# A change to a kernel

A Trainium2 kernel in Tile for eight cores. Each change is traced through the code before it is run; then its result is given, and at the end why.

## The inputs

From the reference program:

~~~python
kernel_name = 'mk_prb_d1_jaxref_r8_314585'
~~~

The reference program's inputs, by name, type and shape, before any split over the cores:

~~~text
L0_attn_x: bfloat16 [4, 1024, 256]
L0_attn_W_kvd: bfloat16 [256, 64]
L0_attn_b_kvd: bfloat16 [64]
L0_attn_W_ku: bfloat16 [64, 2048]
L0_attn_b_ku: bfloat16 [2048]
L0_attn_W_vu: bfloat16 [64, 2048]
L0_attn_b_vu: bfloat16 [2048]
L0_attn_W_kr: bfloat16 [64, 1024]
L0_attn_b_kr: bfloat16 [1024]
L0_attn_W_qd: bfloat16 [256, 192]
L0_attn_b_qd: bfloat16 [192]
L0_attn_W_qu: bfloat16 [192, 2048]
L0_attn_b_qu: bfloat16 [2048]
L0_attn_W_qr: bfloat16 [192, 1024]
L0_attn_b_qr: bfloat16 [1024]
L0_attn_W_o: bfloat16 [2048, 256]
L0_attn_b_o: bfloat16 [256]
L0_ffn_weight: bfloat16 [256, 256]
L0_ffn_bias: bfloat16 [256]
~~~

## The kernel

This version passes the check below. Lines that stand in the diff are not repeated here, as marked.

~~~python
import numpy as np
import concourse.bass as bass
import concourse.tile as tile
from concourse import mybir
F32 = mybir.dt.float32
F16 = mybir.dt.float16
BF = mybir.dt.bfloat16
I32 = mybir.dt.int32
ACT = mybir.ActivationFunctionType
ALU = mybir.AluOpType
AX = mybir.AxisListType
PSUM = bass.MemoryType.PSUM
ALL = [list(range(8))]
def input_shard_spec():
    hb = "hbm"
    return {
        "L0_attn_x": (("core_a", "core_b"), None, None),
        "L0_attn_W_ku": (None, hb),
        "L0_attn_b_ku": (hb,),
        "L0_attn_W_vu": (None, hb),
        "L0_attn_b_vu": (hb,),
        "L0_attn_W_kr": (None, hb),
        "L0_attn_b_kr": (hb,),
        "L0_attn_W_qu": (None, hb),
        "L0_attn_b_qu": (hb,),
        "L0_attn_W_qr": (None, hb),
        "L0_attn_b_qr": (hb,),
        "L0_attn_W_o": (hb, None),
    }
def _tables():
    inv = 1.0 / 10000.0 ** (np.arange(0, 64, 2) / 64.0)
    ang = inv[:, None] * np.arange(1024)[None, :]
    c, s = np.cos(ang), np.sin(ang)
    cos = np.concatenate([c, c, c, c], 0).astype(np.float16)
    sin = np.concatenate([-s, s, -s, s], 0).astype(np.float16)
    return np.stack([cos, sin], 1)
def kernel(tc, ins, outs):
    nc = tc.nc
    g = lambda n: ins["L0_attn_" + n]
    out = outs[0]
    sc = float(1.0 / np.sqrt(192.0))
    ET = mybir.EngineType
    tabs_d = nc.inline_tensor(_tables(), name="ropetab")
    eye = np.eye(128, dtype=np.float16)
    idp_d = nc.inline_tensor(np.stack([eye, eye[np.arange(128) ^ 32]], 1), name="idp")
    with (
        tc.tile_pool(name="cst", bufs=1) as cst,
        tc.tile_pool(name="wrk", bufs=2) as wrk,
# ... lines 49 to 59 stand in the diff
        wcat = cst.tile([128, 2, 256], BF, name="wcat")
        wkv = cst.tile([128, 1024], BF, name="wkv")
        wqua = cst.tile([128, 1024], BF, name="wqua")
        wqub = cst.tile([64, 1024], BF, name="wqub")
        brow = cst.tile([26, 128], BF, name="brow")
        wq1 = cst.tile([128, 512], BF, name="wq1")
        wq2 = cst.tile([128, 512], BF, name="wq2")
        wkr = cst.tile([128, 512], BF, name="wkr")
        tabs = cst.tile([128, 2, 1024], F16, name="tabs")
        wo = cst.tile([128, 8, 256], BF, name="wo")
        wf = cst.tile([128, 2, 256], BF, name="wf")
        bo = cst.tile([128, 2, 256], BF, name="bo")
        row = lambda ap, p=128: ap.rearrange("(t p) -> t p", p=p)
        S_.dma_start(xt[0][:, 0:2, :], xr[:, 0:2, :])
        A_.dma_start(xt[0][:, 2:4, :], xr[:, 2:4, :])
        A_.dma_start(idp[:], idp_d[:, :, :])
        A_.preload_act_table(ACT.Sqrt)
        S_.dma_start(wqua[:], g("W_qu")[0:128, :])
        S_.dma_start(wkv[0:64, :], g("W_ku")[:, :])
        S_.dma_start(wkv[64:128, :], g("W_vu")[:, :])
        S_.dma_start(wcat[:, :, 0:192], g("W_qd").rearrange("(k p) c -> p k c", p=128))
        S_.dma_start(wcat[:, :, 192:256], g("W_kvd").rearrange("(k p) c -> p k c", p=128))
        S_.dma_start(wqub[:], g("W_qu")[128:192, :])
        G_.dma_start(brow[16:17, :], row(g("b_qd")[0:128]))
        G_.dma_start(brow[17:18, 0:64], row(g("b_qd")[128:192], 64))
        G_.dma_start(brow[17:18, 64:128], row(g("b_kvd"), 64))
        G_.dma_start(brow[0:8, :], row(g("b_qu")))
        G_.dma_start(brow[8:12, :], row(g("b_qr")))
        G_.dma_start(brow[12:16, :], row(g("b_kr")))
        G_.dma_start(brow[18:26, :], row(g("b_vu")))
        S_.dma_start(wkr[64:128, :], g("W_kr")[:, :])
        S_.dma_start(wq1[:], g("W_qr")[0:128, :])
        S_.dma_start(wq2[0:64, :], g("W_qr")[128:192, :])
        S_.dma_start(tabs[:, :, 0:512], tabs_d[:, :, 0:512])
        S_.dma_start(xt[1][:], xr[:, 4:8, :])
        S_.dma_start(tabs[:, :, 512:1024], tabs_d[:, :, 512:1024])
        id16 = idp[:, 0, :]
        perm = idp[:, 1, :]
        idb = cst.tile([128, 128], BF, name="idb")
        cmask = cst.tile([128, 128], BF, name="cmask")
        mhalf = cst.tile([128, 4], F32, name="mhalf")
        a1 = cst.tile([128, 4, 2, 64], F16, name="a1")
        a2 = cst.tile([128, 4, 2, 64], F16, name="a2")
        xnT = [cst.tile([128, 2, 512], F16, name=f"xnT{h}") for h in range(2)]
        m0 = [cst.tile([128, 512], F16, name=f"m0_{h}") for h in range(2)]
        m1 = [cst.tile([128, 512], F16, name=f"m1_{h}") for h in range(2)]
        KQ = [cst.tile([128, 8, 2, 512], F16, name=f"KQ{h}") for h in range(2)]
        Vt = [cst.tile([128, 4, 65], F16, name=f"Vt{h}") for h in range(2)]
        bT = cst.tile([128, 26], F32, name="bT")
        bTh = cst.tile([128, 26], BF, name="bTh")
        bqr = cst.tile([128, 4], F32, name="bqr")
        wkvT = cst.tile([128, 8, 128], BF, name="wkvT")
        wquTa = cst.tile([128, 8, 128], BF, name="wquTa")
        wquTb = cst.tile([128, 8, 64], BF, name="wquTb")
        lb = cst.tile([128, 4], F32, name="lb")
        Mt = cst.tile([128, 4, 256], F16, name="Mt")
        bwT = cst.tile([128, 2, 256], F16, name="bwT")
        bsum = cst.tile([128, 256], F32, name="bsum")
        bias2 = cst.tile([128, 256], F32, name="bias2")
        xb = [cst.tile([128, 4, 256], F32, name=f"xb{h}") for h in range(2)]
        a1v = a1[:].rearrange("p t e k -> p t (e k)")
        a2v = a2[:].rearrange("p t e k -> p t (e k)")
        eps = cst.tile([128, 1], F32, name="eps")
        V_.memset(eps[:], 1e-5)
        V_.memset(mhalf[:], -0.5)
        V_.memset(wq2[64:128, :].bitcast(F32), 0.0)
        V_.memset(wkr[0:64, :].bitcast(F32), 0.0)
        V_.memset(a2[64:128].rearrange("p a b c -> p (a b c)").bitcast(F32), 0.0)
        V_.memset(cmask[:], 0.0)
        for h in range(2):
            V_.memset(Vt[h][:, :, 64:65], 1.0)
        class LN:
            def __init__(s, h):
                s.h = h
            def stats(s, lo, hi):
                if lo == 0:
                    s.st = wrk.tile([128, 4, 6], F32, name="st")
                for t in range(lo, hi):
                    V_.bn_stats(s.st[:, t, :], xt[s.h][:, t, :])
            def rstd(s):
                s.mv = wrk.tile([128, 4, 2], F32, name="mv")
                for t in range(4):
                    V_.bn_aggr(s.mv[:, t, :], s.st[:, t, :])
                ve = wrk.tile([128, 4], F32, name="ve")
                s.rs = wrk.tile([128, 4], F32, name="rs")
                if s.h == 0:
                    A_.activation(ve[:], s.mv[:, :, 1], ACT.Sqrt, bias=eps[:])
                    V_.reciprocal(s.rs[:], ve[:])
                    A_.preload_act_table(ACT.Exp)
                    return
                V_.tensor_scalar_add(ve[:], s.mv[:, :, 1], 1e-5)
                G_.tensor_tensor(s.rs[:], ve[:], mhalf[:], op=ALU.pow)
            def scale(s, eng):
                s.xn = wrk.tile([128, 4, 256], F16, name="xn")
                for t in range(4):
# ... lines 155 to 228 stand in the diff
                    T_.matmul(pw[:, j, :], perm, s.r[:, j, :], start=True, stop=True)
# ... lines 230 to 236 stand in the diff
                if direct:
                    V_.tensor_add(e, s.rc[0:64], s.w[0:64])
                    eng.tensor_add(o, s.rc[64:128], s.w[64:128])
                else:
                    ra = wrk.tile([128, 2, 512], F16, name="ra")
                    eng.tensor_add(ra[:], s.rc[:], s.w[:])
# ... lines 243 to 259 stand in the diff
        bwn = cst.tile([128, 2, 256], F16, name="bwn")
        def ffnw():
            al = cst.tile([128, 2], F32, name="al")
            V_.tensor_reduce(al[:], wf[:], axis=AX.X, op=ALU.add, apply_absolute_value=True)
            V_.tensor_scalar_mul(al[:], al[:], 1.0 / 512.0)
            V_.tensor_scalar(bwn[:], wf[:], 0.0, 2.0, op0=ALU.is_ge, op1=ALU.mult)
# ... lines 266 to 277 stand in the diff
        class Unit:
            def __init__(s, *parts):
                s.parts, s.nh, s.n, o = [], 0, 0, 0
                for i, heads in parts:
                    heads = list(heads)
                    nk = 128 * (i + 1)
                    st = 512 if i == 2 else nk
                    s.parts.append((i, heads, o, st, nk, s.nh, s.n))
                    o += st * len(heads)
                    s.nh += len(heads)
# ... lines 288 to 294 stand in the diff
                        q = KQ[hf][:, h, 1, ii * 128:(ii + 1) * 128]
                        for c in range(hf + 1):
                            n = min(512, nk - c * 512)
                            T_.matmul(s.S[:, o + c * 512:o + c * 512 + n], q, KQ[c][:, h, 0, 0:n],
                                      start=True, stop=(c != hf))
                        T_.matmul(s.S[:, o + i * 128:o + nk], idb[:], cmask[:], start=False, stop=True)
                        o += st
            def rowmax(s):
                s.nm = wrk.tile([128, 8], F32, name="nm", bufs=4)
                for i, heads, o, st, nk, e0, b0 in s.parts:
                    n = len(heads)
                    v = s.S[:, o:o + n * st].rearrange("p (e k) -> p e k", k=st)[:, :, 0:nk]
                    V_.tensor_reduce(s.nm[:, e0:e0 + n], v, axis=AX.X, op=ALU.max, negate=True)
            def exp(s):
                s.P = pp.tile([128, 8, 128], F16, name="P")
                for i, heads, o, st, nk, e0, b0 in s.parts:
                    for e in range(len(heads)):
# ... lines 312 to 320 stand in the diff
                        T_.transpose(Tp[:, b, :], s.P[:, b, :], id16)
            def copy(s):
                s.PT = pp.tile([128, 8, 128], F16, name="PT")
                for (Tp, lo, hi), f in zip(s.Tp, (V_.tensor_copy, A_.copy)):
                    f(s.PT[:, lo:hi, :], Tp[:, lo:hi, :])
            def pv(s, ctx, c0):
                for i, heads, o, st, nk, e0, b0 in s.parts:
                    for e in range(len(heads)):
                        for b in range(i + 1):
                            T_.matmul(ctx[:, c0, :], s.PT[:, b0 + b, :], Vt[b // 4][:, b % 4, :],
                                      start=(b == 0), stop=(b == i))
                        c0, b0 = c0 + 1, b0 + i + 1
        def norm(ctx, dsts):
            lo, hi = dsts[0][0], dsts[-1][1]
            rl = wrk.tile([128, 4], F32, name="rl", bufs=4)
            V_.reciprocal(rl[:, lo:hi], ctx[:, lo:hi, 64])
            def mul():
                for a, b, dst in dsts:
                    V_.tensor_mul(dst, ctx[:, a:b, 0:64],
                                  rl[:, a:b].unsqueeze(2).broadcast_to([128, b - a, 64]))
            return mul
# ... lines 342 to 373 stand in the diff
                i, cc = s.i, s.cc
                cc.wait_inc(cc.sems[i], 16, acquire=[every[i][:]])
                o = wrk.tile([128, 4, 256], BF, name="o")
                ev = every[i][:].rearrange("p (b e) c -> p b e c", e=2)
                dst = out[:, i * 128:(i + 1) * 128, :].rearrange("b p c -> p b c")
                for eng, q, lo, hi in ((V_, S_, 0, 2), (V_, A_, 2, 4)) if last else ((G_, S_, 0, 4),):
                    eng.tensor_add(o[:, lo:hi], ev[:, lo:hi, 0, :], ev[:, lo:hi, 1, :])
                    q.dma_start(dst[:, lo:hi], o[:, lo:hi])
        def body(cc):
            L0, L1 = LN(0), LN(1)
            L0.stats(0, 4)
            L0.rstd()
            V_.tensor_copy(idb[:], id16)
            G_.affine_select(cmask[:], cmask[:], pattern=[[-1, 128]], compare_op=ALU.is_ge,
                             fill=-1.0e9, base=0, channel_multiplier=1)
            G_.dma_start(wo[:], g("W_o").rearrange("(h d) c -> d h c", d=128))
            G_.dma_start(wf[:], ins["L0_ffn_weight"].rearrange("(t p) c -> p t c", p=128))
            G_.dma_start(bo[:, 0, :], g("b_o")[:].partition_broadcast(128))
            G_.dma_start(bo[:, 1, :], ins["L0_ffn_bias"][:].partition_broadcast(128))
            G_.tensor_add(bsum[:], bo[:, 0, :], bo[:, 1, :])
            def wtr(src, dst, n, p):
                p = p.bitcast(BF)[:, 0:8 * n].rearrange("p (h k) -> p h k", k=n)
                for h in range(8):
                    T_.transpose(p[:, h, :], src[:, h * 128:(h + 1) * 128], idb[0:n, 0:n])
                A_.copy(dst[:], p)
            L0.scale(V_)
# ... lines 400 to 415 stand in the diff
                T_.matmul(pa[0:64, 1, h // 2, 1 - h % 2, :], wquTb[:, h, :], wkvT[:, h, 0:64], start=True, stop=True)
            for h in range(8):
                e = 1 - h % 2
                T_.matmul(pl[e * 64:(e + 1) * 64, h // 2:h // 2 + 1], wkvT[:, h, 0:64], bTh[:, h:h + 1],
# ... lines 420 to 554 stand in the diff
~~~

## The check

Each version is built for the chip and then run in the instruction-level simulator with its race detector on. The run must end, and the outputs must be finite and agree with the reference within bounds. A version can fail by a data race, a semaphore race, a deadlock, NaN or inf, wrong values, a read of memory that it has not written, or a refusal by the build. The simulator fills memory that was never written with NaN and refuses most reads of bytes that still belong to an earlier tile. Tile gives a tile its slot at its first write; tiles of one tag take their slots in the order in which the code first writes them, while other ready work may be reordered; a deadlock over slots is found when the kernel is built.

## Change 1, to the kernel above

~~~diff
--- before.py
+++ after.py
@@ -49,11 +49,21 @@
         tc.tile_pool(name="pp", bufs=3) as pp,
         tc.tile_pool(name="psS", bufs=1, space=PSUM) as psS,
         tc.tile_pool(name="psT", bufs=1, space=PSUM) as psT,
-        tc.tile_pool(name="psM", bufs=2, space=PSUM) as psM,
+        tc.tile_pool(name="psM", bufs=1, space=PSUM) as psM,
         tc.tile_pool(name="psC", bufs=1, space=PSUM) as psC,
     ):
         S_, A_, V_, G_, T_ = nc.sync, nc.scalar, nc.vector, nc.gpsimd, nc.tensor
         SS = [psS.tile([128, 1024], F32, name=f"S{j}") for j in range(2)]
+        SS.append(psM.tile([128, 1024], F32, name="S2"))
+        cz = psC.tile([128, 512], F32, name="cz")
+        ring = [0]
+        def mb():
+            ring[0] ^= 1
+            return SS[2][:, ring[0] * 512:ring[0] * 512 + 512]
+        def v3(ap, k, dt=F32):
+            return ap.bitcast(dt).rearrange("p (b k) -> p b k", k=k)
+        def c4(n=4):
+            return v3(cz[:, 0:65 * n], 65)
         xr = g("x")[0].rearrange("(t p) c -> p t c", p=128)
         xt = [cst.tile([128, 4, 256], BF, name=f"xt{h}") for h in range(2)]
         idp = cst.tile([128, 2, 128], F16, name="idpt")
@@ -155,74 +165,69 @@
                     eng.tensor_scalar(s.xn[:, t, :], xt[s.h][:, t, :], s.mv[:, t, 0:1], s.rs[:, t:t + 1],
                                      op0=ALU.subtract, op1=ALU.mult)
             def tr(s):
-                px = psM.tile([128, 2, 512], F16, name="M")
+                px = v3(mb(), 512, F16)
                 for t in range(4):
                     for k in range(2):
                         T_.transpose(px[:, k, t * 128:(t + 1) * 128], s.xn[:, t, k * 128:(k + 1) * 128], id16)
-                V_.tensor_copy(xnT[s.h][:], px[:])
-        def proj(h, m, pool, nm):
-            pq = pool.tile([128, 512], F32, name=nm)
+                V_.tensor_copy(xnT[s.h][:], px)
+        def proj(h, m):
+            pq = mb()
             for k in range(2):
-                T_.matmul(pq[:], wcat[:, k, m * 128:(m + 1) * 128], xnT[h][:, k, :], start=(k == 0), stop=(k == 1))
-            def post():
-                if m == 0:
-                    A_.activation(m0[h][:], pq[:], ACT.Identity, bias=bT[:, 16:17])
-                    return
+                T_.matmul(pq, wcat[:, k, m * 128:(m + 1) * 128], xnT[h][:, k, :], start=(k == 0), stop=(k == 1))
+            if m == 1:
                 if h == 0:
-                    V_.tensor_scalar_add(m1[h][:], pq[:], bT[:, 17:18])
+                    V_.tensor_scalar_add(m1[h][:], pq, bT[:, 17:18])
                 else:
-                    A_.activation(m1[h][:], pq[:], ACT.Identity, bias=bT[:, 17:18])
+                    A_.activation(m1[h][:], pq, ACT.Identity, bias=bT[:, 17:18])
                 KTv = KQ[h][:, :, 0, :].rearrange("p (t e) s -> p t e s", e=2)
                 src = m1[h][64:128, :].unsqueeze(1).broadcast_to([64, 4, 512])
                 S_.dma_start(KTv[64:128, :, 0, :], src)
                 S_.dma_start(KTv[0:64, :, 1, :], src)
-            return post
-        def vals(h, pool, nm):
-            pv = pool.tile([128, 4, 128], F16, name=nm)
+            else:
+                A_.activation(m0[h][:], pq, ACT.Identity, bias=bT[:, 16:17])
+        def vals(h, b):
+            pv = v3(b[:, 0:256], 128, F16)
             for b in range(4):
                 T_.transpose(pv[:, b, :], m1[h][:, b * 128:(b + 1) * 128], id16)
-            return lambda: V_.tensor_copy(Vt[h][:, :, 0:64], pv[:, :, 64:128])
+            V_.tensor_copy(Vt[h][:, :, 0:64], pv[:, :, 64:128])
         class Prep:
             def __init__(s, h, t):
                 s.h, s.t = h, t
                 s.cs = slice(t * 128, (t + 1) * 128)
                 tb = tabs[:, :, h * 512:(h + 1) * 512].unsqueeze(2).broadcast_to([128, 2, 2, 512])
                 s.cos, s.sin = tb[:, 0], tb[:, 1]
-            def key(s, pool, nm):
+            def key(s):
                 s.r = wrk.tile([128, 2, 512], F16, name="raw", bufs=4)
-                p = pool.tile([128, 512], F32, name=nm)
-                T_.matmul(p[:], wkr[:, s.cs], m1[s.h][:], start=True, stop=True)
-                return lambda: A_.activation(s.r[:, 0, :], p[:], ACT.Identity, bias=bT[:, 12 + s.t:13 + s.t])
-            def qry(s, pool, nm, first=False):
-                p = pool.tile([128, 512], F32, name=nm)
-                T_.matmul(p[:], wq1[:, s.cs], m0[s.h][:], start=True, stop=False)
-                T_.matmul(p[:], wq2[:, s.cs], m1[s.h][:], start=False, stop=True)
+                p = mb()
+                T_.matmul(p, wkr[:, s.cs], m1[s.h][:], start=True, stop=True)
+                A_.activation(s.r[:, 0, :], p, ACT.Identity, bias=bT[:, 12 + s.t:13 + s.t])
+            def qry(s, first=False):
+                p = mb()
+                T_.matmul(p, wq1[:, s.cs], m0[s.h][:], start=True, stop=False)
+                T_.matmul(p, wq2[:, s.cs], m1[s.h][:], start=False, stop=True)
+                if first:
+                    V_.tensor_scalar(s.r[:, 1, :], p, sc, bqr[:, s.t:s.t + 1], op0=ALU.mult, op1=ALU.add)
+                else:
+                    A_.activation(s.r[:, 1, :], p, ACT.Identity, bias=bqr[:, s.t:s.t + 1], scale=sc)
                 s.w = wrk.tile([128, 2, 512], F16, name="sw", bufs=4)
                 s.rc = wrk.tile([128, 2, 512], F16, name="rc", bufs=4)
-                def post():
-                    if first:
-                        V_.tensor_scalar(s.r[:, 1, :], p[:], sc, bqr[:, s.t:s.t + 1], op0=ALU.mult, op1=ALU.add)
-                        return
-                    A_.activation(s.r[:, 1, :], p[:], ACT.Identity, bias=bqr[:, s.t:s.t + 1], scale=sc)
+                if not first:
                     for a, b in ((0, 32), (32, 0), (64, 96), (96, 64)):
                         S_.dma_start(s.w[a:a + 32], s.r[b:b + 32])
                     G_.tensor_mul(s.rc[:], s.r[:], s.cos)
-                return post
-            def lat(s, direct, pool, nm):
-                pl = pool.tile([128, 512], F32, name=nm)
-                T_.matmul(pl[:], a1v[:, s.t], m0[s.h][:], start=True, stop=False)
-                T_.matmul(pl[:], a2v[:, s.t], m1[s.h][:], start=False, stop=True)
+            def lat(s, direct):
+                pl = mb()
+                T_.matmul(pl, a1v[:, s.t], m0[s.h][:], start=True, stop=False)
+                T_.matmul(pl, a2v[:, s.t], m1[s.h][:], start=False, stop=True)
                 o, e = KQ[s.h][0:64, 2 * s.t + 1, 1, :], KQ[s.h][64:128, 2 * s.t, 1, :]
-                def post():
-                    if direct:
-                        A_.activation(e, pl[64:128], ACT.Identity, bias=lb[64:128, s.t:s.t + 1], scale=sc)
-                        A_.activation(o, pl[0:64], ACT.Identity, bias=lb[0:64, s.t:s.t + 1], scale=sc)
-                    else:
-                        tmp = wrk.tile([128, 512], F16, name="lat")
-                        A_.activation(tmp[:], pl[:], ACT.Identity, bias=lb[:, s.t:s.t + 1], scale=sc)
-                        S_.dma_start(o, tmp[0:64])
-                        S_.dma_start(e, tmp[64:128])
-                return post
+                if direct:
+                    A_.activation(e, pl[64:128], ACT.Identity, bias=lb[64:128, s.t:s.t + 1], scale=sc)
+                    A_.activation(o, pl[0:64], ACT.Identity, bias=lb[0:64, s.t:s.t + 1], scale=sc)
+                else:
+                    tmp = wrk.tile([128, 512], F16, name="lat")
+                    A_.activation(tmp[:], pl, ACT.Identity, bias=lb[:, s.t:s.t + 1], scale=sc)
+                    S_.dma_start(o, tmp[0:64])
+                    S_.dma_start(e, tmp[64:128])
             def fast(s):
                 pw = SS[1][:].rearrange("p (j k) -> p j k", j=2)
                 for j in range(2):
@@ -230,7 +235,7 @@
                 V_.tensor_mul(s.rc[:], s.r[:], s.cos)
                 V_.tensor_mul(s.w[:], pw, s.sin)
             def rope(s, direct, eng):
-                eng.tensor_mul(s.w[:], s.w[:], s.sin)
+                V_.tensor_mul(s.w[:], s.w[:], s.sin)
                 s.add(direct, eng)
             def add(s, direct, eng):
                 e, o = KQ[s.h][0:64, 2 * s.t, :, :], KQ[s.h][64:128, 2 * s.t + 1, :, :]
@@ -243,17 +248,17 @@
                     S_.dma_start(e, ra[0:64])
                     S_.dma_start(o, ra[64:128])
         def outw(j):
-            pm = psM.tile([128, 2, 256], F32, name="M")
+            pm = v3(mb(), 256)
             for h in range(4 * j, 4 * j + 4):
                 t, e = h // 2 - 2 * j, h % 2
                 T_.matmul(pm[e * 64:(e + 1) * 64, t, :], wkvT[:, h, 64:128], wo[:, h, :], start=True, stop=True)
-            return lambda: A_.copy(Mt[:, 2 * j:2 * j + 2, :], pm[:])
+            A_.copy(Mt[:, 2 * j:2 * j + 2, :], pm)
         def outb():
-            pb = psM.tile([128, 256], F32, name="M")
+            pb = mb()[:, 0:256]
             for h in range(8):
-                T_.matmul(pb[:], bTh[:, 18 + h:19 + h].broadcast_to([128, 128]), wo[:, h, :],
+                T_.matmul(pb, bTh[:, 18 + h:19 + h].broadcast_to([128, 128]), wo[:, h, :],
                           start=(h == 0), stop=(h == 7))
-            return lambda: V_.scalar_tensor_tensor(bias2[:], pb[:], 2.0, bsum[:], op0=ALU.mult, op1=ALU.add)
+            V_.scalar_tensor_tensor(bias2[:], pb, 2.0, bsum[:], op0=ALU.mult, op1=ALU.add)
         def resid():
             for h in range(2):
                 G_.tensor_add(xb[h][:], xt[h][:], bias2[:].unsqueeze(1).broadcast_to([128, 4, 256]))
@@ -266,12 +271,11 @@
             for t in range(2):
                 V_.tensor_scalar(bwn[:, t, :], bwn[:, t, :], 1.0, al[:, t:t + 1], op0=ALU.subtract, op1=ALU.mult)
         def ffnt():
-            p = psM.tile([128, 2, 256], F16, name="M")
+            p = v3(mb()[:, 0:256], 256, F16)
             for k in range(2):
                 for t in range(2):
                     T_.transpose(p[:, k, t * 128:(t + 1) * 128], bwn[:, t, k * 128:(k + 1) * 128], id16)
-            return lambda: V_.tensor_copy(bwT[:], p[:])
-        base = cst.tile([128, 8, 256], F32, name="base")
+            V_.tensor_copy(bwT[:], p)
         every = [cst.tile([128, 8, 256], BF, name=f"ev{i}") for i in range(8)]
         mine = [cst.tile([128, 256], BF, name=f"mi{i}") for i in range(8)]
         cn = [cst.tile([128, 8, 64], F16, name=f"cn{i}") for i in range(8)]
@@ -288,7 +292,7 @@
                     s.n += (i + 1) * len(heads)
                 s.i, s.heads = s.parts[0][0], s.parts[0][1]
             def scores(s):
-                s.S = SS[s.k % 2]
+                s.S = SS[s.b]
                 for i, heads, o, st, nk, e0, b0 in s.parts:
                     hf, ii = i // 4, i % 4
                     for h in heads:
@@ -312,9 +316,9 @@
                         A_.activation(s.P[:, b0:b0 + i + 1, :].rearrange("p b k -> p (b k)"), s.S[:, o:o + nk],
                                       ACT.Exp, bias=s.nm[:, e0 + e:e0 + e + 1])
                         o, b0 = o + st, b0 + i + 1
-            def tr(s, tiles):
+            def tr(s, split, tiles):
                 tiles = [t() for t in tiles]
-                m = (s.n + 1) // 2
+                m = (s.n + 1) // 2 if split else 5 * s.n // 8
                 s.Tp = [(tiles[0], 0, m), (tiles[-1], m, s.n)]
                 for Tp, lo, hi in s.Tp:
                     for b in range(lo, hi):
@@ -342,32 +346,25 @@
         class Out:
             def __init__(s, cc, i):
                 s.cc, s.i, s.hf, s.ii = cc, i, i // 4, i % 4
-                s.cnf = cn[i][:].rearrange("p h k -> p (h k)")
-            def pre1(s):
-                s.ps = psM.tile([128, 512], F32, name="M")
-                pt = s.ps[:, 256:512].bitcast(F16).rearrange("p (t k) -> p t k", k=128)
-                for t in range(3):
-                    T_.transpose(pt[:, t, :], s.cnf[:, t * 128:(t + 1) * 128], id16)
-                s.cT = wrk.tile([128, 4, 128], F16, name="cT")
-                A_.copy(s.cT[:, 0:3, :], pt[:, 0:3, :])
-            def pre2(s):
-                po = s.ps[:, 0:256]
+            po = cz[:, 256:512]
+            def ffn(s):
                 for k in range(2):
-                    T_.matmul(po, xnT[s.hf][:, k, s.ii * 128:(s.ii + 1) * 128], bwT[:, k, :],
+                    T_.matmul(s.po, xnT[s.hf][:, k, s.ii * 128:(s.ii + 1) * 128], bwT[:, k, :],
                               start=(k == 0), stop=False)
-                for t in range(3):
-                    T_.matmul(po, s.cT[:, t, :], Mt[:, t, :], start=False, stop=(t == 2))
-                V_.scalar_tensor_tensor(base[:, s.i, :], xb[s.hf][:, s.ii, :], 0.5, po, op0=ALU.mult, op1=ALU.add)
-            def tr(s, tile=None):
-                pt = tile() if tile else psM.tile([128, 8, 128], F16, name="M")[:]
-                T_.transpose(pt[:, 0, :], s.cnf[:, 384:512], id16)
-                s.c3 = wrk.tile([128, 128], F16, name="c3")
-                V_.tensor_copy(s.c3[:], pt[:, 0, :])
+            def tr(s, lo=0, hi=4, tile=None, eng=None):
+                pt = tile() if tile else v3(s.po, 128, F16)
+                cnf = cn[s.i][:].rearrange("p h k -> p (h k)")
+                for t in range(lo, hi):
+                    T_.transpose(pt[:, t, :], cnf[:, t * 128:(t + 1) * 128], id16)
+                if lo == 0:
+                    s.cT = wrk.tile([128, 4, 128], F16, name="cT")
+                (eng or A_.copy)(s.cT[:, lo:hi, :], pt[:, lo:hi, :])
+            def mm(s, lo=0, hi=4):
+                for t in range(lo, hi):
+                    T_.matmul(s.po, s.cT[:, t, :], Mt[:, t, :], start=False, stop=(t == 3))
             def send(s):
                 i, cc = s.i, s.cc
-                po = psM.tile([128, 256], F32, name="M")
-                T_.matmul(po[:], s.c3[:], Mt[:, 3, :], start=True, stop=True)
-                V_.tensor_add(mine[i][:], base[:, i, :], po[:])
+                V_.scalar_tensor_tensor(mine[i][:], xb[s.hf][:, s.ii, :], 0.5, s.po, op0=ALU.mult, op1=ALU.add)
                 cc.remote_dma_broadcast_einops(every[i][:], mine[i][:], remote_sem=cc.sems[i],
                                                repeat="R p f -> S p R f")
             def fin(s, last=False):
@@ -400,16 +397,16 @@
             L0.tr()
             wtr(wqua, wquTa, 128, SS[0][:, 0:512])
             wtr(wkv, wkvT, 128, SS[1][:, 0:512])
-            p = psC.tile([128, 26], BF, name="ctx")
-            T_.transpose(p[:], brow[:], idb[0:26, 0:26])
-            V_.tensor_copy(bT[:], p[:])
+            p = cz[:, 0:13].bitcast(BF)
+            T_.transpose(p, brow[:], idb[0:26, 0:26])
+            V_.tensor_copy(bT[:], p)
             V_.tensor_copy(bTh[:], bT[:])
             V_.tensor_scalar_mul(bqr[:], bT[:, 8:12], sc)
-            proj(0, 1, psM, "M")()
-            proj(0, 0, psM, "M")()
+            proj(0, 1)
+            proj(0, 0)
             wtr(wqub, wquTb, 64, SS[1][:, 512:1024])
             pa = SS[0][:].rearrange("p (j t e k) -> p j t e k", j=2, t=4, e=2)
-            pl = psC.tile([128, 4], F32, name="ctx")
+            pl = cz[:, 16:20]
             for h in range(8):
                 T_.matmul(pa[:, 0, h // 2, 1 - h % 2, :], wquTa[:, h, :], wkvT[:, h, 0:64], start=True, stop=True)
             for h in range(8):
@@ -420,135 +417,130 @@
                           start=True, stop=True)
             pr = {(h, t): Prep(h, t) for h in range(2) for t in range(4)}
             q = pr[0, 0]
-            q.key(psM, "M")()
-            V_.tensor_scalar_mul(lb[:], pl[:], sc)
-            q.qry(psM, "M", first=True)()
+            q.key()
+            V_.tensor_scalar_mul(lb[:], pl, sc)
+            q.qry(first=True)
             A_.copy(a1[:], pa[:, 0])
             A_.copy(a2[0:64], pa[0:64, 1])
             q.fast()
-            q.lat(True, psM, "M")()
+            q.lat(True)
             q2 = pr[0, 1]
-            q2.key(psM, "M")()
-            q2.qry(psM, "M")()
+            q2.key()
+            q2.qry()
             q.add(True, V_)
             L1.stats(0, 4)
-            units, groups = [], {}
-            def put(us, per):
-                for a in range(0, len(us), per):
-                    g_ = list(range(len(units), len(units) + per))
-                    units.extend(us[a:a + per])
-                    for k in g_:
-                        groups[k] = g_
-            def half0(t):
+            units = []
+            for t in range(4):
                 hs = [2 * t, 2 * t + 1]
-                put([Unit((3, hs)), Unit((2, hs)), Unit((1, hs), (0, hs))], 1)
-            def half1(t, per):
-                put([Unit((i, [h])) for i in (7, 6, 5, 4) for h in (2 * t, 2 * t + 1)], per)
-            half0(0)
-            half0(1)
-            half0(2)
-            half1(0, 4)
-            half1(1, 4)
-            half1(2, 4)
-            half0(3)
-            half1(3, 2)
+                units += [Unit((3, hs)), Unit((2, hs)), Unit((1, hs), (0, hs))]
+            n1 = len(units)
+            K0 = n1 + 2
+            order = (5, 6, 7, 4)
+            for i, hs in ((5, (0, 1, 2, 3)), (6, (0, 1, 2, 3)), (5, (4, 5, 6, 7)), (6, (4, 5, 6, 7)),
+                          (7, range(8)), (4, range(8))):
+                units += [Unit((i, [h])) for h in hs]
             N = len(units)
             for k in range(N):
-                units[k].k = k
-            done = {i: max(k for k in range(N) if any(p[0] == i for p in units[k].parts)) for i in range(8)}
-            pdone = {i: max(k for k in range(N - 11) if any(p[0] == i for p in units[k].parts)) for i in range(8)}
-            M = (psM, "M")
-            K = lambda h, t: (lambda: pr[h, t].key(*M))
-            Q = lambda h, t: (lambda: pr[h, t].qry(*M))
-            L = lambda h, t: (lambda: pr[h, t].lat(False, *M))
+                units[k].b = k % 2 if k < K0 + 2 else (k - K0) % 3
+            done = {i: max(k for k in range(N) if units[k].i == i) for i in order}
+            xy, zz, pe = [], {}, {}
+            K = lambda h, t: (lambda: pr[h, t].key())
+            Q = lambda h, t: (lambda: pr[h, t].qry())
+            L = lambda h, t: (lambda: pr[h, t].lat(False))
             R = lambda h, t, d, e: (lambda: pr[h, t].rope(d, e))
-            xx = {0: K(0, 2), 1: L(0, 2), 2: lambda: proj(1, 0, *M), 3: Q(1, 0), 4: lambda: vals(1, *M)}
-            yy = {0: Q(0, 2), 1: lambda: proj(1, 1, *M), 2: K(1, 0), 3: L(1, 0)}
-            zz = {0: [R(0, 1, True, V_)], 2: [R(0, 2, True, V_)], 5: [R(1, 0, False, V_)], 7: [ffnw],
-                  11: [R(1, 1, False, G_)], 13: [resid], 18: [R(1, 2, False, G_)], 22: [R(0, 3, False, G_)],
-                  27: [R(1, 3, False, G_)]}
+            P = lambda h, t: [K(h, t), Q(h, t), L(h, t)]
+            xy += P(0, 2) + [lambda: proj(1, 1), lambda: proj(1, 0)] + P(0, 3)
+            xy += [lambda: vals(1, mb()), lambda: outw(0)] + P(1, 0) + P(1, 1) + [lambda: outw(1), outb, ffnt]
+            xy += P(1, 2) + P(1, 3)
+            zz = {0: [R(0, 1, True, V_)], 1: [R(0, 2, False, V_)], 4: [R(0, 3, False, V_)], 6: [ffnw],
+                  7: [R(1, 0, False, V_)], 9: [R(1, 1, False, V_)], 12: [R(1, 2, False, G_)],
+                  14: [R(1, 3, False, G_), resid]}
             pe = {1: [L1.tr]}
-            late = {6: K(1, 1), 7: Q(1, 1), 8: L(1, 1), 9: lambda: outw(0), 10: lambda: outw(1), 11: outb, 12: ffnt,
-                    13: K(1, 2), 14: Q(1, 2), 15: L(1, 2), 17: K(0, 3), 18: Q(0, 3), 19: L(0, 3),
-                    22: K(1, 3), 23: Q(1, 3), 24: L(1, 3)}
             outs_ = {i: Out(cc, i) for i in range(8)}
             def at(n, f):
                 zz.setdefault(n, []).append(f)
             for j, i in enumerate((3, 2, 1, 0)):
-                at(16 + 4 * j, outs_[i].pre1)
-                at(17 + 4 * j, outs_[i].pre2)
-            for i in (7, 6, 5, 4):
-                b = pdone[i] // 4 * 4 + 5
-                b = {7: 30, 6: 32, 5: 34, 4: 35}[i]
-                at(b, outs_[i].pre1)
-                at(b + 1, outs_[i].pre2)
-            for i in (3, 2, 1, 0, 7, 6, 5):
                 o = outs_[i]
-                b = done[i] + 1 + (i == 0)
+                at(15 + 2 * j, o.tr)
+                at(16 + 2 * j, o.ffn)
+                at(16 + 2 * j, o.mm)
+                at(16 + 2 * j, o.send)
+                at(18 + 2 * j, lambda o=o: o.fin())
+            o = outs_[order[-1]]
+            for i in order[:-1]:
+                o = outs_[i]
+                b = done[i] + 2
                 at(b, o.tr)
+                at(b + 1, o.ffn)
+                at(b + 1, o.mm)
                 at(b + 1, o.send)
                 at(b + 3, lambda o=o: o.fin())
-            ctxs = {}
-            TT = [lambda: psT.tile([128, 8, 128], F16, name="T")[:], lambda: psM.tile([128, 8, 128], F16, name="M")[:]]
-            bank = lambda j, b: (lambda: SS[j % 2][:, b * 512:(b + 1) * 512].bitcast(F16).rearrange(
-                "p (b k) -> p b k", k=128))
+            o = outs_[order[-1]]
+            TT = lambda: psT.tile([128, 8, 128], F16, name="T")[:]
+            bank = lambda j, b: (lambda: v3(SS[(j - K0) % 3][:, b * 512:(b + 1) * 512], 128, F16))
             def finish(k):
-                u, g_ = units[k], groups[k]
-                if k == g_[0]:
-                    ctxs[0] = psC.tile([128, 4, 65], F32, name="ctx")
-                ctx = ctxs[0]
-                u.pv(ctx, k - g_[0])
-                if len(g_) == 1:
-                    return norm(ctx, [(e0, e0 + len(hs), cn[i][:, hs[0]:hs[0] + len(hs), :])
-                                      for i, hs, o, st, nk, e0, b0 in u.parts])
-                if k >= N - 2:
-                    h = u.heads[0]
-                    return norm(ctx, [(k - g_[0], k - g_[0] + 1, cn[u.i][:, h:h + 1, :])])
-                if k == g_[-1]:
-                    return norm(ctx, [(a, a + 2, cn[units[g_[a]].i][:, u.heads[0] - 1:u.heads[0] + 1, :])
-                                      for a in range(0, len(g_), 2)])
-                return lambda: None
+                u = units[k]
+                if k < n1:
+                    ctx = c4()
+                    u.pv(ctx, 0)
+                    return lambda: norm(ctx, [(e0, e0 + len(hs), cn[i][:, hs[0]:hs[0] + len(hs), :])
+                                              for i, hs, o, st, nk, e0, b0 in u.parts])
+                h, ctx = u.heads[0], c4(2)
+                u.pv(ctx, h % 2)
+                lo, hi = {N - 2: (0, 1), N - 1: (1, 2)}.get(k, (0, 2 if h % 2 else 0))
+                if hi:
+                    return lambda: norm(ctx, [(lo, hi, cn[u.i][:, h // 2 * 2 + lo:h // 2 * 2 + hi, :])])
+                return lambda: (lambda: None)
             units[0].scores()
             units[0].rowmax()
             units[1].scores()
             L1.rstd()
             units[1].rowmax()
-            vals(0, psC, "ctx")()
-            q2.lat(False, psM, "M")()
+            vals(0, cz)
+            q2.lat(False)
             units[0].exp()
-            L1.scale(V_)
-            post = None
-            for k in range(N - 1):
+            L1.scale(G_)
+            nop = lambda: (lambda: None)
+            for k in range(K0):
                 units[k + 1].exp()
-                if post:
-                    post()
-                if k + 2 < N:
-                    units[k + 2].scores()
-                    units[k + 2].rowmax()
-                if k in xx:
-                    xx[k]()()
-                mul = finish(k - 1) if k else (lambda: None)
+                units[k + 2].scores()
+                units[k + 2].rowmax()
+                if xy:
+                    xy.pop(0)()
+                mul = (finish(k - 1) if k else nop)()
                 for f in pe.get(k, []):
                     f()
-                units[k].tr(TT)
+                units[k].tr(k >= n1, [TT])
                 units[k].copy()
                 mul()
-                if k in yy:
-                    yy[k]()()
-                post = late[k]() if k in late else None
+                if xy:
+                    xy.pop(0)()
                 for f in zz.get(k, []):
                     f()
-            o = outs_[units[-1].i]
-            units[N - 1].tr([bank(N, 0), bank(N, 1)])
+            assert not xy
+            units[K0 + 2].scores()
+            for k in range(K0, N - 1):
+                units[k + 1].exp()
+                units[k].tr(True, [TT])
+                if k + 2 < N:
+                    units[k + 2].rowmax()
+                if k + 3 < N:
+                    units[k + 3].scores()
+                nrm = finish(k - 1)
+                units[k].copy()
+                nrm()()
+                for f in zz.get(k, []):
+                    f()
+            units[N - 1].tr(True, [bank(N, 0), bank(N, 1)])
             units[N - 1].copy()
-            finish(N - 2)()
-            finish(N - 1)()
-            o.tr(bank(N - 1, 0))
+            finish(N - 2)()()
+            o.tr(0, 3, lambda: psT.tile([128, 4, 128], F16, name="T")[:])
+            finish(N - 1)()()
+            o.tr(3, 4, bank(N - 2, 0), V_.tensor_copy)
+            o.ffn()
+            o.mm(0, 4)
             o.send()
-            for n in range(N - 1, N + 4):
-                for f in zz.get(n, []):
-                    f()
             o.fin(True)
         with tc.collective(replica_groups=ALL, shared_outs=[e[:] for e in every], sems=8) as cc:
-            with tc.manual_schedule(engines={ET.PE, ET.Activation, ET.DVE, ET.Pool}):
+            with tc.manual_schedule(engines={ET.PE, ET.Activation, ET.DVE}):
                 body(cc)
~~~

### Trace

1. Hunks in order.
 - Pools: psM gets `bufs=1` and holds one tile S2 of two banks. psC holds one bank `cz`. Helpers `mb`, `v3` and `c4` are added.
 - `tr`, `proj`, `vals`, `key`, `qry`, `lat`, `outw`, `outb` and `ffnt` write into halves of S2 and evacuate at once.
 - `rope` multiplies on DVE.
 - `base` is removed. `Unit.scores` uses `SS[s.b]`, and in the two loops `Unit.tr` puts both halves into one T tile.
 - `Out` uses `po = cz[:, 256:512]`.
 - The body gets new unit order, queues `xy` and `zz`, two loops and a new tail. `L1.scale` moves to GpSimd.
 - Pool leaves the `manual_schedule` set.

2. PSUM space. S0, S1 and S2 are 128x1024 F32, 4 KiB or two banks each: six. T is 8x128 F16 = 2 KiB: one. `cz` is 512 F32: one. The total is eight of eight banks. Removing `base` frees 8 KiB per partition of SBUF.

3. Views. `v3(mb(), 512, F16)` is 1024 halves as 2x512, matching `px`. `v3(b[:, 0:256], 128, F16)` is 4x128. `cz[:, 0:13].bitcast(BF)` is 26 columns, as `brow` needs. `c4()` takes columns 0:260 and `po` starts at 256, so four columns overlap. Is `po` live while a four-head unit uses 256:260?

4. Units: four t values times three give n1 = 12, so K0 = 14. Then 5 (12-15), 6 (16-19), 5 (20-23), 6 (24-27), 7 (28-35), 4 (36-43); N = 44. The last four-head unit is 11; `finish(11)` and its `mul()` run at k=12. The first use of `po` is `at(15 + 2 * j, o.tr)`, k=15. Later units use `c4(2)`, columns 0:130. The overlap is never live on both sides.

5. Does a `start` in `cz` break an open sum? The Trainium skill's PSUM page says a first_mm matmul clears the written-bits of the whole bank in its quadrants, leaving data. The `pv` matmuls of one head are consecutive on PE. `o.ffn, o.mm` are adjacent in `zz[16 + 2j]` and in the tail, and `tr` into `po` precedes `ffn`. Even-head column 0 keeps its data while the odd head starts column 1, and nothing adds to column 0 again. No open group is cut.

6. Queue `xy`: 3+2+3+2+3+3+3+3+3 = 25 thunks; 14 trips pop two each, 28 places, so `assert not xy` holds. Pops: P(0,2) at k=0,0,1; `proj(1,1)` at the second pop of k=1; `proj(1,0)` k=2; P(0,3) k=2,3,3; `vals(1)` and `outw(0)` k=4; P(1,0) k=5,5,6; P(1,1) k=6,7,7; `outw(1)`, `outb` k=8; `ffnt` k=9; P(1,2) k=9,10,10; P(1,3) k=11,11,12. Is `xnT[1]` written before `proj(1,1)`? `pe = {1: [L1.tr]}` runs in k=1 ahead of the second pop, so yes.

7. Ropes against reads. R(0,1) k=0, unit 3 scores at k=1. R(0,2) k=1, unit 6 at k=4. R(0,3) k=4 after Q at k=3, unit 9 at k=7. R(1,0) k=7, unit 12 at k=10. R(1,1) k=9, unit 14 at k=12. R(1,2) k=12, unit 20 at k=17. R(1,3) k=14, unit 22 at k=19. `ffnw` k=6 precedes `ffnt` k=9; `resid` k=14 follows `outb` and precedes the send at 16. `Vt[1]` at k=4 precedes the first half-1 `pv` at k=13. Every read finds its writer earlier in the code.

8. Score buffers. `k % 2 if k < K0 + 2 else (k - K0) % 3`: unit 14 is 0, 15 is 1, 16 is 2, 17 is 0. S2 also serves `mb()`, whose last call is L(1,3) at k=12; unit 16 scores after the first loop. At k=14: `exp` of 15 (rowmax at k=13), `tr` 14, rowmax 16, scores 17 into S0, read by `exp` of 14 at k=13. At k=30: exp 31, rowmax 32, scores 33 into SS[1], last read by unit 30's exp at k=29. At k=42: exp 43, no scores. The rotation is consistent.

9. Slots. P has three: at k, unit k+1 is written while k is read. In the two loops PT(k-1) is read by `finish(k-1)` before `copy` of k. T has one slot; its transposes and two copies finish before the next first write. `raw`, `sw` and `rc` have four, and at most about three Preps are live. No tile waits on a later reader of its own tag.

10. `copy` lets DVE and ACT read one T bank. Could this be a bank collision? The language serialises any two engines on one bank of a tensor, so the reads are ordered. The same rule orders DVE on `ctx` against ACT on `po` inside `cz`.

11. Returned lambdas. `(finish(k-1) if k else nop)()` gives `mul`. In the second loop `nrm()()` runs reciprocal and multiply, and the `nop` shape returns a callable twice. For k = N-2, (0,1) writes head 6; for N-1, (1,2) writes head 7.

12. Output rows. done[5]=23: tr 25, send 26, fin 28. done[6]=27: 29, 30, 32. done[7]=35: finish at k=36, tr 37, send 38, fin 40. Rows 3..0: tr 15 to 21, fin 18 to 24. All fall at or below 42. Row 4 is in the tail: `bank(N, ·)` is SS[0], last unit 41, read by exp at k=40; `bank(N - 2, 0)` is SS[1], unit 42, read at k=41. `o.tr(0, 3, ...)` needs heads 0-5, and unit 41 finishes at k=42. `o.tr(3, 4, ...)` follows `finish(N - 1)()()`. `cT` is made at lo=0 only. Eight sends, eight waits.

13. Operands. `send` reads SBUF `xb` and one PSUM input, which is legal for DVE. GpSimd in `scale` reads SBUF `xt`, `mv`, `rs` only. The result, 0.5·xb + po with all four cT products, equals the removed `base` sum.

14. With Pool outside the manual set, could `wait_inc` on a row precede its send? The engine carrying that wait and the ordering edge are in builder code not printed. In code order each fin follows its send by two trips, and both name `every[i]`. Data edges still order Pool's arithmetic.

15. Forecast: the riskiest new access is `po` sharing the `cz` bank with `ctx`, closed by `at(16 + 2 * j, o.ffn)` followed directly by `o.mm`, and by `c4(2)` after unit 11. Nothing traced fails; the residual doubt is Pool's freer order around the collective. The version should pass.

Verdict before the run: it passes the check (chance of passing: 77 in 100).

### Result

The version passed the check.

## Why change 1 passed

A near version produced NaN or inf:

~~~text
concourse.bass_interp.WorkerFailure: Worker process crashed during simulation: 1 (exit code 1), 2 (exit code 1), 3 (exit code 1), 4 (exit code 1), 5 (exit code 1), 6 (exit code 1), 7 (exit code 1), 8 (exit code 1)
Worker 1 raised bass_rust.NonfiniteError: rl_1108 has 2112 nonfinite elements, 12.890625%
(The other workers' errors are in this exception's `raised`, and on stderr.)
~~~

From that version to this one:

~~~diff
--- before.py
+++ after.py
@@ -293,5 +293,5 @@
                 s.i, s.heads = s.parts[0][0], s.parts[0][1]
             def scores(s):
-                s.S = SS[s.k % s.mod]
+                s.S = SS[s.b]
                 for i, heads, o, st, nk, e0, b0 in s.parts:
                     hf, ii = i // 4, i % 4
@@ -442,5 +442,5 @@
             N = len(units)
             for k in range(N):
-                units[k].k, units[k].mod = k, 2 if k < n1 else 3
+                units[k].b = k % 2 if k < K0 + 2 else (k - K0) % 3
             done = {i: max(k for k in range(N) if units[k].i == i) for i in order}
             xy, zz, pe = [], {}, {}
@@ -478,5 +478,5 @@
             o = outs_[order[-1]]
             TT = lambda: psT.tile([128, 8, 128], F16, name="T")[:]
-            bank = lambda j, b: (lambda: v3(SS[j % 3][:, b * 512:(b + 1) * 512], 128, F16))
+            bank = lambda j, b: (lambda: v3(SS[(j - K0) % 3][:, b * 512:(b + 1) * 512], 128, F16))
             def finish(k):
                 u = units[k]
~~~

The easiest place to break is S2: `mb()` hands out its halves while the same tile is the third score buffer. The last `mb()` user is `L(1,3)`, popped first at k=12, after that trip's `units[k + 2].scores()` and `rowmax()` for unit 14. `k % 2 if k < K0 + 2 else (k - K0) % 3` keeps units 14 and 15 in S0 and S1. Unit 16 is the first in S2, scored after `assert not xy`.

The near version switched at `n1`: `2 if k < n1 else 3` sends unit 14 to `SS[2]` (14 % 3). Counting calls, `L(1,3)` is the 35th `mb()`, so it takes columns 512:1024. Unit 14 holds 768 score columns, so 512:768, mask included, become latent projections before `exp` at k=13. The row maximum is already taken.

The message fits: 2112 is 12.890625% of 16384, which is 128 x 2 x 64, a two-head `norm` with `rl` broadcast, and 2112 is 33 x 64, so 33 reciprocals were nonfinite. Likely this is the norm of heads 2 and 3 of block 5, units 14 and 15; the message does not name the unit. How the corrupted rows made `rl` nonfinite is not shown. The deciding rule, that ordered reuse of a buffer must not precede its last read, comes from the code; ordering the accesses does not save the scores.

On a chip. No chip run of this version is shown, and a pass in the simulator leaves that open.

The trace in hindsight. The forecast was right. Step 8 decided it: units 14 and 15 stay on S0 and S1, the last `mb()` call is at k=12 and unit 16 is scored after the first loop; step 6's pop list supplies that count. Step 15 ranked `po` in `cz` as riskiest, while the near run broke at S2, which step 8 had closed. No step that the verdict rests on is false, but some say slightly too much. Step 1 puts all of `vals` in S2, though `vals(0, cz)` writes into `cz`. Step 13 equates the result with the removed `base` sum, though `base` held three of the four products and the old `send` added the fourth. Step 14 says that each fin follows its send by two trips, though in the tail `o.fin(True)` follows `o.send()` directly. Step 14 left open, resting on unprinted builder code, which engine carries `wait_inc`; by default it executes nothing and holds no engine, and later accesses to `every[i]` wait. The result settles the doubt about Pool's freer order for the check. Step 9's "at most about three Preps" is an estimate.

To carry over. When a scratch PSUM tile is later reused as a rotating score buffer, list the last trip that takes scratch from it and the first unit scored into it; no scratch may be taken from it between a unit's scores and their last read, so place the switch by that, not merely where the unit type changes.
